# FM interaction kernel: planner's DMA timing model, where the linear bias enters, and how the first group's weight sums are built

A Trainium2 kernel in Tile, reviewed for correctness before it was run.

## The reference

~~~python
import numpy as np
import jax
import jax.numpy as jnp
def _softmax(x, axis=-1):
    return jax.nn.softmax(x, axis=axis)
def _gelu(x):
    return jax.nn.gelu(x, approximate=True)
def _silu(x):
    return jax.nn.silu(x)
def _sigmoid(x):
    return jax.nn.sigmoid(x)
def _layernorm(x, axis=-1, eps=1e-5):
    m = jnp.mean(x, axis=axis, keepdims=True)
    v = jnp.var(x, axis=axis, keepdims=True)
    return (x - m) / jnp.sqrt(v + eps)
def _scatter_add(tgt, idx, src, axis=0):
    return tgt.at[idx].add(src)
def _segment_sum(src, seg, n):
    return jax.ops.segment_sum(src, seg, n)
kernel_name = 'mk_rec_standalone_d1_rec_572006'
def setup_inputs(seed: int = 0):
    np.random.seed(seed)
    _w = jnp.asarray
    def _rec_inputs():
        import jax
        import jax.numpy as jnp
        _rk = jax.random.key(seed)
        r_x = -0.000520686 + 1.00062 * jax.random.normal(jax.random.fold_in(_rk, 1), (1024, 512), jnp.float32)
        return r_x
    r_x = _rec_inputs()
    def _L0_rec_setup():
        import jax, jax.numpy as jnp
        import numpy as np
        FEATURE_SIZE = 512
        MODEL_SIZE = 512
        EMBEDDING_SIZE = 64
        BATCH = 4096
        key = jax.random.key(seed)
        k_x, k_w, k_lw, k_lb = jax.random.split(key, 4)
        x = jax.random.normal(k_x, (BATCH, FEATURE_SIZE), dtype=jnp.float32)
        weight = jax.random.uniform(k_w, (EMBEDDING_SIZE, FEATURE_SIZE, MODEL_SIZE), dtype=jnp.float32)
        bound = 1.0 / np.sqrt(FEATURE_SIZE)
        lin_w = jax.random.uniform(k_lw, (MODEL_SIZE, FEATURE_SIZE), dtype=jnp.float32, minval=-bound, maxval=bound)
        lin_b = jax.random.uniform(k_lb, (MODEL_SIZE,), dtype=jnp.float32, minval=-bound, maxval=bound)
        return {'x': x, 'weight': weight, 'lin_w': lin_w, 'lin_b': lin_b}
    _L0_rec_all = _L0_rec_setup()
    _L0_rec_in = {k: v for k, v in _L0_rec_all.items() if k in ('weight', 'lin_w', 'lin_b', )}
    del _L0_rec_all
    return {
        "r_x": r_x,
        "L0_rec_weight": _L0_rec_in["weight"],
        "L0_rec_lin_w": _L0_rec_in["lin_w"],
        "L0_rec_lin_b": _L0_rec_in["lin_b"],
    }
def reference(r_x, L0_rec_weight, L0_rec_lin_w, L0_rec_lin_b):
    import jax
    import jax.numpy as jnp
    def _L0_rec_ref(x, weight, lin_w, lin_b):
        import jax, jax.numpy as jnp
        import numpy as np
        FEATURE_SIZE = 512
        MODEL_SIZE = 512
        EMBEDDING_SIZE = 64
        BATCH = 4096
        out_lin = x @ lin_w.T + lin_b
        xv = jnp.einsum('bf,efm->bem', x, weight)
        zp = jnp.einsum('bf,efm->bem', jnp.square(x), jnp.square(weight))
        interaction = 0.5 * jnp.sum(jnp.square(xv) - zp, axis=1)
        return out_lin + interaction
    y = _L0_rec_ref(r_x, L0_rec_weight, L0_rec_lin_w, L0_rec_lin_b)
    return y
~~~

## The kernel before

This version passed the check below.

~~~python
import heapq
from collections import defaultdict
from contextlib import ExitStack
from types import SimpleNamespace
import concourse.bass as bass
import concourse.tile as tile
from concourse import mybir
from concourse.bass import ts
from concourse._compat import with_exitstack
F32 = mybir.dt.float32
AF = mybir.ActivationFunctionType
ALU = mybir.AluOpType
AX = mybir.AxisListType
P = 128
G = 2
ORDER = (1, 6, 2, 7, 5, 4, 3)
SLOT = {1: 0, 7: 1, 2: 2, 4: 3, 5: 4, 6: 5, 3: 6}
PLACE = {5: -6, 3: -2, 1: 0, 6: 3, 2: 4, 7: 6, 4: 9}
PE, DVE, ACT, POOL, SP = "PE", "DVE", "ACT", "POOL", "SP"
class Plan:
    HOP = 0.3
    def __init__(self):
        self.ops = []
        self.writer = {}
        self.readers = defaultdict(list)
    def add(self, costs, emit, reads=(), writes=(), key=None, land=0.0, both=False):
        op = SimpleNamespace(
            n=len(self.ops), costs=costs, emit=emit, key=key, land=land,
            deps=set(), succ=[], latest=None, end=None, both=both,
        )
        for r in reads:
            if r in self.writer:
                op.deps.add(self.writer[r])
        for w in writes:
            op.deps.update(self.readers[w])
            if w in self.writer:
                op.deps.add(self.writer[w])
        for r in reads:
            self.readers[r].append(op.n)
        for w in writes:
            self.writer[w], self.readers[w] = op.n, []
        op.deps.discard(op.n)
        self.ops.append(op)
    def order(self):
        ops = self.ops
        chain = sorted((o for o in ops if o.key is not None), key=lambda o: o.key)
        t = 0.0
        for o in chain:
            o.latest = t
            t += o.costs[PE]
        for o in reversed(ops):
            for d in o.deps:
                ops[d].succ.append(o.n)
        waiting = [len(o.succ) for o in ops]
        stack = [o for o in ops if not o.succ]
        while stack:
            o = stack.pop()
            latest = t if o.latest is None else o.latest
            cost = min(o.costs.values()) + o.land + self.HOP
            for x in o.succ:
                latest = min(latest, ops[x].latest - cost)
            o.latest = latest
            for d in o.deps:
                waiting[d] -= 1
                if not waiting[d]:
                    stack.append(ops[d])
        left = [len(o.deps) for o in ops]
        pending = {e: set() for e in (PE, ACT, DVE, POOL, SP)}
        free = dict.fromkeys(pending, 0.0)
        running = dict.fromkeys(pending)
        times = [self.HOP]
        done, late, nxt = [], 0.0, 0
        def release(o):
            for e in o.costs:
                pending[e].add(o.n)
        def ready(o):
            return max([0.0] + [ops[d].end for d in o.deps]) + self.HOP
        def longer(e, by):
            free[e] += by
            running[e].end += by
            heapq.heappush(times, free[e])
            heapq.heappush(times, running[e].end + self.HOP)
        for o in ops:
            if not left[o.n]:
                release(o)
        def pick(e, now):
            if e == PE:
                if nxt < len(chain):
                    o = chain[nxt]
                    if not left[o.n] and ready(o) <= now + 1e-6:
                        return o
                return None
            at = {n: ready(ops[n]) for n in pending[e]}
            for n in sorted((n for n in at if at[n] <= now + 1e-6),
                            key=lambda n: (ops[n].latest, n)):
                o = ops[n]
                until = now + o.costs[e]
                if not any(
                    now + 1e-6 < at[u] < until - 0.2
                    and ops[u].latest < o.latest
                    and ops[u].latest + late < until + 0.1
                    for u in at
                ):
                    return o
            return None
        while len(done) < len(ops):
            now = heapq.heappop(times)
            moved = True
            while moved:
                moved = False
                for e in pending:
                    if free[e] > now + 1e-6:
                        continue
                    o = pick(e, now)
                    if o is None:
                        continue
                    moved = True
                    if e == PE:
                        nxt += 1
                        late = max(late, now - o.latest)
                    cost = o.costs[e]
                    if e == DVE and o.both and free[POOL] > now + 0.1:
                        over = free[POOL] - now
                        cost += 0.9 * over
                        longer(POOL, 0.35 * over)
                    elif e == POOL and free[DVE] > now + 0.1 and running[DVE].both:
                        over = free[DVE] - now
                        cost += 0.5 * over
                        longer(DVE, 0.9 * over)
                    free[e] = now + cost
                    running[e] = o
                    o.end = free[e] + o.land
                    heapq.heappush(times, free[e])
                    heapq.heappush(times, o.end + self.HOP)
                    for f in o.costs:
                        pending[f].discard(o.n)
                    done.append((o, e))
                    for x in o.succ:
                        left[x] -= 1
                        if not left[x]:
                            release(ops[x])
        return done
@with_exitstack
def kernel_body(
    ctx: ExitStack,
    tc: tile.TileContext,
    xT: bass.AP,
    weight: bass.AP,
    lin_wT: bass.AP,
    lin_b: bass.AP,
    out: bass.AP,
):
    nc = tc.nc
    NG, NQ, _, NCB, KH, N = weight.shape
    B = xT.shape[1]
    M = out.shape[1]
    NB = B // P
    NK = 2 * KH
    MG = M // NG
    MI = MG // 4
    E = N // MI
    H = B // 2
    Q = B // 4
    sb = ctx.enter_context(tc.tile_pool(name="sb", bufs=1))
    dram = ctx.enter_context(
        tc.tile_pool(name="dram", bufs=1, space=bass.MemoryType.DRAM)
    )
    ps = ctx.enter_context(
        tc.tile_pool(name="ps", bufs=1, space=bass.MemoryType.PSUM)
    )
    ctx.enter_context(tc.manual_schedule())
    buf = {}
    def make(name, shape, pool=sb):
        buf[name] = pool.tile(shape, F32, tag=name, name=name)
        return name
    def ring(tag, n, shape, pool=sb):
        names = [make(f"{tag}_{i}", shape, pool) for i in range(n)]
        state = [0]
        def take():
            state[0] += 1
            return names[(state[0] - 1) % n]
        return take
    half = [P, 2, N]
    x_all = sb.tile([P, 7, 7, Q], F32, tag="x_all", name="x_all")
    for i in range(1, 8):
        buf[f"X{i}"] = x_all[:, i - 1]
    for q in ("w11", "w12", "w21", "w22a", "w22b", "T1", "T2"):
        make(q, [P, 2, 2, N])
    for pos in range(4):
        make(f"oa{pos}", half)
        make(f"ob{pos}", half)
    t_ring = {k: ring(f"t{k}", 2, [P, N]) for k in range(1, 5)}
    p5_ring, p53_ring = ring("p5", 3, half), ring("p53", 3, half)
    c_ring, wsq_ring = ring("c", 3, half), ring("wsq", 2, half)
    make("b1", [P, G, N], ps)
    make("b3", [P, G, N], ps)
    b2_ring = ring("b2", 2, [P, G, N], ps)
    acc_ring = ring("acc", 2, [P, NB, MG])
    w2_sum = sb.tile([P, NK, M], F32, tag="w2_sum", name="w2_sum")
    bias = buf["t4_1"]
    acc_dram = dram.tile([P, NB, M], F32, tag="accd", name="accd")
    lin_dram = dram.tile([P, NB, M], F32, tag="lind", name="lind")
    plan = Plan()
    engines = {DVE: nc.vector, POOL: nc.gpsimd}
    PAIR = 1.72
    def two_input(engine, o, a, b, sub, size=1024):
        costs = {DVE: 0.08 + 1.06 * size / 1024, POOL: 0.14 + 2.19 * size / 1024}
        def emit(e):
            f = engines[e].tensor_sub if sub else engines[e].tensor_add
            f(o, a, b)
        return {engine: costs[engine]}, emit
    def whole(o, a, b, psum=False):
        costs, emit = two_input(DVE if psum else POOL, buf[o], buf[a], buf[b], False)
        plan.add(costs, emit, (a, b), (o,))
    def act(o, i, func, reads, writes, cost=1.04):
        def emit(_):
            if func is None:
                nc.scalar.copy(o, i)
            else:
                nc.scalar.activation(o, i, func)
        plan.add({ACT: cost}, emit, reads, writes)
    def reduce(o, i, reads, writes):
        plan.add(
            {DVE: 1.14},
            lambda _: nc.vector.tensor_reduce(
                o, i.rearrange("p a (m e) -> p a m e", e=E), axis=AX.X, op=ALU.add
            ),
            reads, writes,
        )
    def dma(o, i, reads, writes, cost=2.4, land=1.5, queue=nc.sync):
        plan.add({SP: cost}, lambda _: queue.dma_start(o, i), reads, writes, land=land)
    x_src = xT.rearrange("(p k) b -> p k b", k=NK)
    lw_src = lin_wT.rearrange("(p k) m -> p k m", k=NK)
    def landing(name, at):
        plan.add({SP: 0.0}, None, (), (name,), land=at)
    for k in range(NK):
        q, r = divmod(k, KH)
        x0, x1, l = f"oa{q}", f"oa{2 + q}", f"ob{q}"
        nc.sync.dma_start(buf[x0][:, r, :], x_src[:, k, ts(0, H)])
        nc.scalar.dma_start(buf[l][:, r, :], lw_src[:, k, :])
        nc.sync.dma_start(buf[x1][:, r, :], x_src[:, k, ts(1, H)])
        for name in (x0, l, x1):
            landing((name, r), 4.3 + 2.6 * k)
    nc.gpsimd.dma_start(bias, lin_b.partition_broadcast(P))
    landing("first loads", 9.0)
    zero = buf["t1_0"]
    nc.vector.memset(zero, 0.0)
    for j in range(2):
        nc.tensor.matmul(
            buf["b1"][:, j, :], zero[:, 0:P], zero, start=True, stop=True
        )
    plan.add({PE: 4.0}, None, (), ("b1",), key=-2000)
    lin_banks = ["b3", "b1", "b2_0", "b2_1"]
    for k in range(NK):
        q, r = divmod(k, KH)
        for g, bank in enumerate(lin_banks):
            h = g // 2
            late = k == NK - 1 and g == 3
            def emit(_, k=k, q=q, r=r, g=g, h=h, bank=bank):
                for j in range(G):
                    nc.tensor.matmul(
                        buf[bank][:, j, :],
                        buf[f"oa{2 * h + q}"][:, r, ts((g * G + j) % (NB // 2), P)],
                        buf[f"ob{q}"][:, r, :],
                        start=(k == 0),
                        stop=(k == NK - 1),
                    )
            plan.add({PE: PAIR}, emit, ((f"oa{2 * h + q}", r), (f"ob{q}", r)),
                     (bank,), key=PLACE[5] + 0.5 if late else -1000 + 4 * k + g)
    for g, bank in enumerate(lin_banks):
        o = ("ob2", "ob3", "c_0", "c_1")[g]
        for j in range(G):
            costs, emit = two_input(DVE, buf[o][:, j, :], buf[bank][:, j, :], bias, False, 512)
            plan.add(costs, emit, (bank, "t4_1"), ((o, j),))
        dma(lin_dram[:, ts(g, G), :], buf[o], ((o, 0), (o, 1)), (o,))
    def block4(i):
        return buf[f"X{i}"][:, 0:4, :].rearrange("p (k q) b -> p k (q b)", k=2)
    a_buf = {"A11": "oa0", "A12": "oa1", "A21": "oa2", "A22": "oa3"}
    def a_parts(*names):
        return tuple((a_buf[n], r) for n in names if n in a_buf for r in range(KH)) + tuple(
            n for n in names if n not in a_buf
        )
    def a_ap(n):
        return buf[a_buf[n]] if n in a_buf else block4(int(n[1]))
    for i, n in ((1, "A11"), (2, "A12"), (4, "A22")):
        act(block4(i), a_ap(n), None, a_parts(n), (f"X{i}",))
    def x_sum(writes, o, a, b, kind, reads, size):
        if kind != "-a - b":
            costs, emit = two_input(DVE, o, a, b, kind == "a - b", size)
        else:
            costs = two_input(DVE, o, a, b, True, size)[0]
            def emit(_):
                nc.vector.scalar_tensor_tensor(o, a, -1.0, b, ALU.mult, ALU.subtract)
        plan.add(costs, emit, reads, writes, both=True)
    for i, a, b, kind in (
        (5, "A22", "A21", "a - b"),
        (6, "X5", "A11", "-a - b"),
        (7, "A11", "A21", "a - b"),
        (3, "X6", "A12", "-a - b"),
    ):
        x_sum((f"X{i}",), block4(i), a_ap(a), a_ap(b), kind, a_parts(a, b), 1024)
    for lo, hi in ((0, 1), (1, 7)):
        a11, a21, a12, a22, s1, s2, s4 = (x_all[:, lo:hi, s, :] for s in range(7))
        names = tuple(f"X{i + 1}" for i in range(lo, hi))
        for o, a, b, kind in (
            (s1, a21, a22, "a + b"),
            (s2, s1, a11, "a - b"),
            (s4, a12, s2, "a - b"),
            (a21, a11, a21, "a - b"),
        ):
            x_sum(names, o, a, b, kind, names, Q * (hi - lo))
    for n in a_buf.values():
        plan.add({SP: 0.0}, None, (), (n,) + tuple((n, r) for r in range(KH)))
    for n in ("ob0", "ob1", "ob2", "ob3", "c_0", "c_1"):
        plan.add({SP: 0.0}, None, (), (n, (n, 0), (n, 1)))
    QUAD = ("w11", "w12", "w21", "w22")
    def w(g, q):
        return q + "ab"[g % 2] if q == "w22" else q
    def load(g, q):
        n = w(g, QUAD[q])
        dma(buf[n], weight[g, q], ("first loads",), (n,), 4.8)
    def load_more(n, src, reads=()):
        plan.add(
            {POOL: 1.0},
            lambda _: nc.gpsimd.dma_start(buf[n], src, accum_op=ALU.add),
            (n,) + reads, (n,), land=8.0,
        )
    def outer_sum(g, which):
        if which < 3:
            n = f"T{which}"
            dma(buf[n], weight[g, 0], ("first loads",), (n,), 4.8)
            for q in (1, 3)[:which]:
                load_more(n, weight[g, q])
        elif which == 3:
            load_more("w12", weight[g, 3])
        else:
            load_more("w21", buf["T2"], ("T2",))
    def w_squares(g, q):
        row, col = divmod(QUAD.index(q), 2)
        for c in range(NCB):
            n, sq = w(g, q), wsq_ring()
            act(buf[sq], buf[n][:, c], AF.Square, (n,), (sq,), 1.07)
            m = g * MG + (2 * col + c) * MI
            reduce(w2_sum[:, ts(row, KH), m:m + MI], buf[sq], (sq,), (("w2", row, m),))
    def finish(g, i, n, pos):
        row, col = {2: (0, 0), 3: (0, 1), 4: (1, 0), 5: (1, 1)}[i]
        q, cc = divmod(pos, 2)
        b, m = (row * 2 + q) * G, (col * 2 + cc) * MI
        act(buf[n], buf[n], AF.Square, (n,), (n,), 1.07)
        reduce(buf[acc_name[g]][:, b:b + G, m:m + MI], buf[n], (n,), ((acc_name[g], i, pos),))
    ADDEND = {6: "oa", 2: "oa", 7: "ob", 4: "oa", 3: "ob"}
    TARGET = {1: "oa", 6: "ob", 2: "oa", 7: "oa", 4: "oa", 3: "ob"}
    RHS = {1: "w11", 2: "w21", 3: "w22", 4: "w21", 5: "T1", 6: "T2", 7: "w12"}
    acc_name = {}
    acc_parts = [(i, pos) for i in (2, 3, 4, 5) for pos in range(4)]
    def tree(s, g, i):
        r = w(g, RHS[i])
        b11, b21, b12, b22 = (buf[r][:, c, k, :] for c in range(NCB) for k in range(KH))
        t = {k: t_ring[k]() for k in range(1, 5)}
        for k, a, b, reads in (
            (1, b12, b11, (r,)),
            (2, b22, buf[t[1]], (r, t[1])),
            (3, b22, b12, (r,)),
            (4, b21, buf[t[2]], (r, t[2])),
        ):
            costs, emit = two_input(POOL, buf[t[k]], a, b, True, 512)
            plan.add(costs, emit, reads, (t[k],))
        rhs = {
            1: (b11, r), 2: (b21, r), 3: (b22, r), 4: (buf[t[4]], t[4]),
            5: (buf[t[1]], t[1]), 6: (buf[t[2]], t[2]), 7: (buf[t[3]], t[3]),
        }
        def product(p, b, first):
            op, name = rhs[p]
            def emit(_):
                for j in range(G):
                    nc.tensor.matmul(
                        buf[b][:, j, :], buf[f"X{i}"][:, SLOT[p], ts(j, P)], op,
                        start=first, stop=True, skip_group_check=True,
                    )
            plan.add({PE: PAIR}, emit, (name, f"X{i}", b), (b,), key=7 * s + PLACE[p])
        def copy(o, b):
            act(buf[o], buf[b], None, (b,), (o,))
        def target(pos):
            return f"{TARGET[i]}{pos}"
        def early(pos):
            return pos == 3 and i in (2, 7, 4, 3)
        def outer_psum(b, pos):
            if i == 1:
                copy(f"oa{pos}", b)
            elif i == 5:
                o = c_ring()
                whole(o, f"oa{pos}", b, psum=True)
                whole(f"ob{pos}", f"ob{pos}", b, psum=True)
                finish(g, i, o, pos)
            else:
                o = target(pos)
                whole(o, b, f"{ADDEND[i]}{pos}", psum=True)
                if i in (2, 4, 3):
                    finish(g, i, o, pos)
        def outer_sbuf(b, p, pos):
            if i == 1:
                whole(f"oa{pos}", b, p, psum=True)
            elif i == 5:
                o = c_ring()
                whole(p, b, p, psum=True)
                whole(o, f"oa{pos}", p)
                whole(f"ob{pos}", f"ob{pos}", p)
                finish(g, i, o, pos)
            else:
                a, o = f"{ADDEND[i]}{pos}", target(pos)
                if early(pos):
                    whole(o, b, p, psum=True)
                else:
                    z = p if o == a else o
                    whole(z, b, p, psum=True)
                    whole(o, z, a)
                if i in (2, 4, 3):
                    finish(g, i, o, pos)
        b2, p5, p53 = b2_ring(), p5_ring(), p53_ring()
        product(5, "b3", True)
        if early(3):
            whole(p5, "b3", f"{ADDEND[i]}3", psum=True)
        else:
            copy(p5, "b3")
        product(3, "b3", False)
        copy(p53, "b3")
        product(1, "b1", True)
        copy(b2, "b1")
        product(6, b2, False)
        outer_sbuf(b2, p53, 1)
        product(2, "b1", False)
        outer_psum("b1", 0)
        product(7, b2, False)
        outer_sbuf(b2, p5, 3)
        product(4, b2, False)
        outer_psum(b2, 2)
    for g in range(NG):
        acc_name[g] = acc_ring()
        load(g, 0)
        outer_sum(g, 2)
        for q in (1, 2, 3):
            load(g, q)
        outer_sum(g, 1)
        w_squares(g, "w12")
        for idx, i in enumerate(ORDER):
            if i == 1:
                w_squares(g, "w11")
            if i == 2:
                w_squares(g, "w21")
            if i == 7:
                outer_sum(g, 3)
            if i == 4:
                outer_sum(g, 4)
            if i == 5:
                w_squares(g, "w22")
            tree(7 * g + idx, g, i)
        if g + 1 < NG:
            names = tuple((acc_name[g], *k) for k in acc_parts)
            dma(acc_dram[:, :, ts(g, MG)], buf[acc_name[g]], names, names + (("accd", g),))
    for n in ("w11", "w12", "w21", "T1", "T2", w(NG, "w22")):
        for c in range(2):
            buf[n, c] = buf[n][:, c]
        plan.add({SP: 0.0}, None, (), (n, (n, 0), (n, 1)))
    xe = {(h, q): (("w11", "w12")[h], q) for h in range(2) for q in range(2)}
    last = acc_name[NG - 1]
    edge = M - MG
    acc_all = tuple((n, c) for n in ("T2", w(NG, "w22")) for c in range(2))
    lin_all = tuple((n, c) for n in ("w21", "T1") for c in range(2))
    for (h, q), n in xe.items():
        dma(buf[n], x_src[:, ts(q, KH), ts(h, H)], (), (n,))
    for g in range(NB // G):
        n, a = lin_all[g], acc_all[g]
        dma(buf[a][:, :, 0:edge], acc_dram[:, ts(g, G), 0:edge],
            tuple(("accd", x) for x in range(NG - 1)), (a,))
        dma(buf[n], lin_dram[:, ts(g, G), :], (), (n,))
    for n in xe.values():
        plan.add(
            {DVE: 1.24},
            lambda _, x=buf[n]: nc.vector.scalar_tensor_tensor(
                x, x, -0.5, x, ALU.mult, ALU.mult
            ),
            (n,), (n,),
        )
    def add_acc(g, lo, hi, a, reads):
        l = buf[lin_all[g]][:, :, lo:hi]
        plan.add(
            {DVE: 0.15 + 1.09 * (hi - lo) / N},
            lambda _: nc.vector.scalar_tensor_tensor(l, a, 0.5, l, ALU.mult, ALU.add),
            reads + (lin_all[g],), (lin_all[g],),
        )
    for g in range(NB // G):
        add_acc(g, 0, edge, buf[acc_all[g]][:, :, 0:edge], (acc_all[g],))
    for g in range(NB // G):
        rows = {0: (2, 3), 1: (4, 5)}[g // 2]
        reads = tuple((last, i, 2 * (g % 2) + c) for i in rows for c in range(2))
        add_acc(g, edge, M, buf[last][:, ts(g, G), :], reads)
    out_dst = out.rearrange("(n p) m -> p n m", p=P)
    last_key = 7 * (7 * NG - 1) + PLACE[4]
    w2_parts = tuple(("w2", row, m * MI) for row in range(2) for m in range(M // MI))
    for g, bank in enumerate(("b3", "b1", "b2_0", "b2_1")):
        o = acc_all[g]
        h = g // 2
        for j in range(G):
            def emit(_, bank=bank, g=g, h=h, j=j):
                for k in range(NK):
                    nc.tensor.matmul(
                        buf[bank][:, j, :],
                        buf[xe[h, k // KH]][:, k % KH, ts((g * G + j) % (NB // 2), P)],
                        w2_sum[:, k, :],
                        start=(k == 0), stop=(k == NK - 1),
                    )
            plan.add({PE: 2 * PAIR}, emit, (xe[h, 0], xe[h, 1]) + w2_parts,
                     ((bank, j),) + ((bank,) if j == 0 else ()),
                     key=last_key - 0.5 if (g, j) == (0, 0) else last_key + 1 + 2 * g + j)
            costs, emit = two_input(
                DVE, buf[o][:, j, :], buf[bank][:, j, :], buf[lin_all[g]][:, j, :], False, 512
            )
            plan.add(costs, emit, ((bank, j), lin_all[g], o), ((o, "out", j),))
            dma(out_dst[:, g * G + j, :], buf[o][:, j, :], ((o, "out", j),), ())
    for op, engine in plan.order():
        if op.emit:
            op.emit(engine)
def kernel(r_x, L0_rec_weight, L0_rec_lin_w, L0_rec_lin_b):
    import numpy as np
    import concourse.bacc as bacc
    from concourse.bass_utils import run_bass_kernel_spmd
    w = np.asarray(L0_rec_weight)
    n_e, n_f, n_m = w.shape
    p, n_k, width = 128, n_f // 128, 512
    m_in = width // n_e
    groups = n_m // (4 * m_in)
    w = w.reshape(n_e, p, 2, n_k // 2, groups, 2, 2, m_in).transpose(4, 2, 5, 1, 6, 3, 7, 0)
    arrays = {
        "xT": np.ascontiguousarray(np.asarray(r_x).T),
        "weight": np.ascontiguousarray(w).reshape(groups, 4, p, 2, n_k // 2, width),
        "lin_wT": np.ascontiguousarray(np.asarray(L0_rec_lin_w).T),
        "lin_b": np.ascontiguousarray(L0_rec_lin_b),
    }
    nc = bacc.Bacc("TRN2", target_bir_lowering=False, num_devices=1)
    args = [
        nc.dram_tensor(n, a.shape, F32, kind="ExternalInput").ap()
        for n, a in arrays.items()
    ]
    shape = (arrays["xT"].shape[1], arrays["lin_wT"].shape[1])
    args.append(nc.dram_tensor("out", shape, F32, kind="ExternalOutput").ap())
    with tile.TileContext(nc) as tc:
        kernel_body(tc, *args)
    r = run_bass_kernel_spmd(nc, [arrays], core_ids=[0])
    return r.results[0]["out"]
~~~

## The change

The change gives the static planner a better DMA model. Each transfer has a short issue cost, time on a shared wire and a landing delay, and the SP queue holds a transfer until 50 µs before its deadline. The early bias load is dropped, so the linear term leaves PSUM by a plain ScalarE copy and goes to DRAM. At the end the bias is broadcast into the result buffers and the spilled linear term is added by an accumulating DMA. For the first group, T1 and T2 are computed on VectorE from weights already loaded, instead of by accumulating DMAs.

~~~diff
--- before.py
+++ after.py
@@ -18,15 +18,17 @@
 PLACE = {5: -6, 3: -2, 1: 0, 6: 3, 2: 4, 7: 6, 4: 9}
 PE, DVE, ACT, POOL, SP = "PE", "DVE", "ACT", "POOL", "SP"
 class Plan:
     HOP = 0.3
+    AHEAD = 50.0
     def __init__(self):
         self.ops = []
         self.writer = {}
         self.readers = defaultdict(list)
-    def add(self, costs, emit, reads=(), writes=(), key=None, land=0.0, both=False):
+    def add(self, costs, emit, reads=(), writes=(), key=None, land=0.0,
+            move=0.0, both=False):
         op = SimpleNamespace(
-            n=len(self.ops), costs=costs, emit=emit, key=key, land=land,
+            n=len(self.ops), costs=costs, emit=emit, key=key, land=land, move=move,
             deps=set(), succ=[], latest=None, end=None, both=both,
         )
         for r in reads:
             if r in self.writer:
@@ -55,9 +57,9 @@
         stack = [o for o in ops if not o.succ]
         while stack:
             o = stack.pop()
             latest = t if o.latest is None else o.latest
-            cost = min(o.costs.values()) + o.land + self.HOP
+            cost = min(o.costs.values()) + o.move + o.land + self.HOP
             for x in o.succ:
                 latest = min(latest, ops[x].latest - cost)
             o.latest = latest
             for d in o.deps:
@@ -68,9 +70,9 @@
         pending = {e: set() for e in (PE, ACT, DVE, POOL, SP)}
         free = dict.fromkeys(pending, 0.0)
         running = dict.fromkeys(pending)
         times = [self.HOP]
-        done, late, nxt = [], 0.0, 0
+        done, late, nxt, wire = [], 0.0, 0, 9.0
         def release(o):
             for e in o.costs:
                 pending[e].add(o.n)
         def ready(o):
@@ -93,8 +95,11 @@
             at = {n: ready(ops[n]) for n in pending[e]}
             for n in sorted((n for n in at if at[n] <= now + 1e-6),
                             key=lambda n: (ops[n].latest, n)):
                 o = ops[n]
+                if e == SP and o.latest - self.AHEAD > now + 1e-6:
+                    heapq.heappush(times, o.latest - self.AHEAD)
+                    return None
                 until = now + o.costs[e]
                 if not any(
                     now + 1e-6 < at[u] < until - 0.2
                     and ops[u].latest < o.latest
@@ -129,8 +134,11 @@
                         longer(DVE, 0.9 * over)
                     free[e] = now + cost
                     running[e] = o
                     o.end = free[e] + o.land
+                    if o.move:
+                        wire = max(wire, free[e]) + o.move
+                        o.end = wire + o.land
                     heapq.heappush(times, free[e])
                     heapq.heappush(times, o.end + self.HOP)
                     for f in o.costs:
                         pending[f].discard(o.n)
@@ -196,9 +204,8 @@
     make("b3", [P, G, N], ps)
     b2_ring = ring("b2", 2, [P, G, N], ps)
     acc_ring = ring("acc", 2, [P, NB, MG])
     w2_sum = sb.tile([P, NK, M], F32, tag="w2_sum", name="w2_sum")
-    bias = buf["t4_1"]
     acc_dram = dram.tile([P, NB, M], F32, tag="accd", name="accd")
     lin_dram = dram.tile([P, NB, M], F32, tag="lind", name="lind")
     plan = Plan()
     engines = {DVE: nc.vector, POOL: nc.gpsimd}
@@ -226,10 +233,10 @@
                 o, i.rearrange("p a (m e) -> p a m e", e=E), axis=AX.X, op=ALU.add
             ),
             reads, writes,
         )
-    def dma(o, i, reads, writes, cost=2.4, land=1.5, queue=nc.sync):
-        plan.add({SP: cost}, lambda _: queue.dma_start(o, i), reads, writes, land=land)
+    def dma(o, i, reads, writes, move=1.75):
+        plan.add({SP: 0.45}, lambda _: nc.sync.dma_start(o, i), reads, writes, land=2.0, move=move)
     x_src = xT.rearrange("(p k) b -> p k b", k=NK)
     lw_src = lin_wT.rearrange("(p k) m -> p k m", k=NK)
     def landing(name, at):
         plan.add({SP: 0.0}, None, (), (name,), land=at)
@@ -240,10 +247,8 @@
         nc.scalar.dma_start(buf[l][:, r, :], lw_src[:, k, :])
         nc.sync.dma_start(buf[x1][:, r, :], x_src[:, k, ts(1, H)])
         for name in (x0, l, x1):
             landing((name, r), 4.3 + 2.6 * k)
-    nc.gpsimd.dma_start(bias, lin_b.partition_broadcast(P))
-    landing("first loads", 9.0)
     zero = buf["t1_0"]
     nc.vector.memset(zero, 0.0)
     for j in range(2):
         nc.tensor.matmul(
@@ -268,12 +273,10 @@
             plan.add({PE: PAIR}, emit, ((f"oa{2 * h + q}", r), (f"ob{q}", r)),
                      (bank,), key=PLACE[5] + 0.5 if late else -1000 + 4 * k + g)
     for g, bank in enumerate(lin_banks):
         o = ("ob2", "ob3", "c_0", "c_1")[g]
-        for j in range(G):
-            costs, emit = two_input(DVE, buf[o][:, j, :], buf[bank][:, j, :], bias, False, 512)
-            plan.add(costs, emit, (bank, "t4_1"), ((o, j),))
-        dma(lin_dram[:, ts(g, G), :], buf[o], ((o, 0), (o, 1)), (o,))
+        act(buf[o], buf[bank], None, (bank,), (o,))
+        dma(lin_dram[:, ts(g, G), :], buf[o], (o,), (("lind", g),))
     def block4(i):
         return buf[f"X{i}"][:, 0:4, :].rearrange("p (k q) b -> p k (q b)", k=2)
     a_buf = {"A11": "oa0", "A12": "oa1", "A21": "oa2", "A22": "oa3"}
     def a_parts(*names):
@@ -310,26 +313,31 @@
         ):
             x_sum(names, o, a, b, kind, names, Q * (hi - lo))
     for n in a_buf.values():
         plan.add({SP: 0.0}, None, (), (n,) + tuple((n, r) for r in range(KH)))
-    for n in ("ob0", "ob1", "ob2", "ob3", "c_0", "c_1"):
+    for n in ("ob0", "ob1"):
         plan.add({SP: 0.0}, None, (), (n, (n, 0), (n, 1)))
     QUAD = ("w11", "w12", "w21", "w22")
     def w(g, q):
         return q + "ab"[g % 2] if q == "w22" else q
     def load(g, q):
         n = w(g, QUAD[q])
-        dma(buf[n], weight[g, q], ("first loads",), (n,), 4.8)
+        dma(buf[n], weight[g, q], (), (n,), 3.5)
     def load_more(n, src, reads=()):
         plan.add(
-            {POOL: 1.0},
+            {POOL: 0.9},
             lambda _: nc.gpsimd.dma_start(buf[n], src, accum_op=ALU.add),
-            (n,) + reads, (n,), land=8.0,
+            (n,) + reads, (n,), land=2.5, move=5.5,
         )
     def outer_sum(g, which):
-        if which < 3:
+        if g == 0 and which < 3:
+            o, a, b = (("T1", "w11", "w12"), ("T2", "w22a", "T1"))[which - 1]
+            for c in range(NCB):
+                costs, emit = two_input(DVE, buf[o][:, c], buf[a][:, c], buf[b][:, c], False)
+                plan.add(costs, emit, (a, b), (o,), both=True)
+        elif which < 3:
             n = f"T{which}"
-            dma(buf[n], weight[g, 0], ("first loads",), (n,), 4.8)
+            dma(buf[n], weight[g, 0], (), (n,), 3.5)
             for q in (1, 3)[:which]:
                 load_more(n, weight[g, q])
         elif which == 3:
             load_more("w12", weight[g, 3])
@@ -435,13 +443,12 @@
         product(4, b2, False)
         outer_psum(b2, 2)
     for g in range(NG):
         acc_name[g] = acc_ring()
-        load(g, 0)
-        outer_sum(g, 2)
-        for q in (1, 2, 3):
+        for q in range(4):
             load(g, q)
         outer_sum(g, 1)
+        outer_sum(g, 2)
         w_squares(g, "w12")
         for idx, i in enumerate(ORDER):
             if i == 1:
                 w_squares(g, "w11")
@@ -471,9 +478,11 @@
     for g in range(NB // G):
         n, a = lin_all[g], acc_all[g]
         dma(buf[a][:, :, 0:edge], acc_dram[:, ts(g, G), 0:edge],
             tuple(("accd", x) for x in range(NG - 1)), (a,))
-        dma(buf[n], lin_dram[:, ts(g, G), :], (), (n,))
+        for j in range(G):
+            dma(buf[n][:, j, :], lin_b.partition_broadcast(P), (), ((n, "bias", j),), 1.0)
+        load_more(n, lin_dram[:, ts(g, G), :], (("lind", g), (n, "bias", 0), (n, "bias", 1)))
     for n in xe.values():
         plan.add(
             {DVE: 1.24},
             lambda _, x=buf[n]: nc.vector.scalar_tensor_tensor(
~~~

## The check

The check is the build for the chip, then a run in the instruction-level simulator with its race detector on. The run must end, and the outputs must be finite and agree with the reference within bounds. The ways it can end:

A. it passes
B. a data race: two accesses to the same memory (SBUF, PSUM or DRAM) that nothing orders, a PSUM bank conflict among them
C. a semaphore race: a wait that different increments can meet, or an increment or clear that is not ordered with a wait and can change what the wait sees
D. deadlock or hang: instructions wait on each other for ever, whether the build finds the cycle, the simulator stops, or the run times out
E. NaN or inf turns up in an output or on the way
F. wrong values: finite, but they differ from the reference by more than the check allows
G. a read of memory that was never written or still holds another tile's data, or an access out of bounds
H. the build refuses the kernel: no space, an operand or instruction that the hardware rules do not allow, or a check of the builder such as low-precision accumulation
I. the chip stops the program with an error

## The review, before the run

`manual_schedule()` issues instructions in the order `plan.order()` returns. Tile then synchronises real accesses in that order. Missing semaphores are therefore not the main risk. The main risk is an operation whose `reads`/`writes` keys omit a real hazard, because the planner may then emit it on the wrong side of its neighbours.

**Checked and found safe**
- Linear spill: `act(buf[o], buf[bank], None, (bank,), (o,))` is followed by a DMA that reads `(o,)` and writes `("lind", g)`. Later writers of `ob2`, `ob3`, `c_0` and `c_1` find that DMA in `readers[o]`, so dropping their markers is harmless.
- PSUM banks: product 5 on `b3` and product 1 on `b1` wait for the ScalarE copy through the bank key. The late `b2_1` matmul keeps its place in the PE chain.
- First-group sums: T1 = w11+w12 and T2 = w22a+T1 match the old DMA sums, and `w(0,"w22")` is `w22a`. All four loads are planned first. The later `load_more("w12", …)` waits for these readers.
- `bias` no longer borrows `t4_1`, and nothing else refers to it.
- Planner progress: the SP hold pushes `o.latest - self.AHEAD` onto `times` before returning None. `wire` changes `o.end` before it is pushed. No stall is visible.
- Accumulation stays on `nc.gpsimd`, which the Trainium skill's DMA page requires. Shapes are [128,2,512] on both sides, and `lin_dram` is written before it is read through `("lind", g)`.

**Least trusted place: the bias broadcast at the end**

`dma(buf[n][:, j, :], lin_b.partition_broadcast(P), (), ((n, "bias", j),), 1.0)` has no reads. Its only write key is new, for example `(("w21",0),"bias",0)`. The markers that retire the weight buffers write `(n, (n,0), (n,1))`, and no key links the two. The old line wrote `(n,)` and so waited for the marker. The new transfer has an empty `deps` set and is released at time zero, although its target is `w21` or `T1`, which hold live weights. Only AHEAD holds it back.

Its issue time, with T the sum of PE chain costs:
- The output add has latest T−0.91, the edge `add_acc` T−1.43 and the large `add_acc` T−2.9.
- `load_more` costs 0.9+5.5+2.5+0.3 = 9.2, so its latest is T−12.1.
- The bias DMA costs 0.45+1.0+2.0+0.3 = 3.75, so its latest is T−15.85.
- SP may therefore issue it from T−65.85. All eight are out about 4 µs later.

The last uses of those buffers, in the stall-free chain:
- Seven final operations of 3.44 follow the last product.
- The last tree but one (i=4, RHS `w21`) runs product 2 at key 7L−3. Eight more products and the early final operation follow it before those seven, so it starts near T−43. Its product 3 starts near T−53.
- Tree i=5 (RHS `T1`) runs product 2 near T−55.

The simulated PE can only be later than this chain, which widens the gap. The bias writes are therefore emitted before the last group's trees 5 and 4 have finished reading `T1` and `w21`. Tile faithfully preserves that wrong order. The eight transfers cover all of both buffers, so later subtractions and matmuls read bias values (about ±0.044) as weights.

If `load_more("w21", buf["T2"], …)` is emitted after the bias, T2 also leaks into the linear result.

**Effect:** columns 480..511, the last group, get a wrong interaction term. That term is of order thousands, so no reasonable tolerance hides it. The bytes have all been written and are finite, so neither NaN nor an unwritten read appears. Each access is ordered by Tile, so the race detector has nothing to report.

**Chances:** A 7%, B 2%, C 1%, D 2%, E 1%, F 84%, G 1%, H 2%, I 0%.

Forecast: F

## The result

The version gave wrong values.

~~~text
output 0 (1024, 512): relative error 2.177e+00 (under 2e-2 is asked for); farthest at (537, 488): 1044176.125 for -1424.880859375
~~~

## The repair

A later version passed the same check. Against the failing version:

~~~diff
--- before.py
+++ after.py
@@ -480,8 +480,8 @@
         dma(buf[a][:, :, 0:edge], acc_dram[:, ts(g, G), 0:edge],
             tuple(("accd", x) for x in range(NG - 1)), (a,))
         for j in range(G):
-            dma(buf[n][:, j, :], lin_b.partition_broadcast(P), (), ((n, "bias", j),), 1.0)
-        load_more(n, lin_dram[:, ts(g, G), :], (("lind", g), (n, "bias", 0), (n, "bias", 1)))
+            dma(buf[n][:, j, :], lin_b.partition_broadcast(P), (), (n,), 1.0)
+        load_more(n, lin_dram[:, ts(g, G), :], (("lind", g),))
     for n in xe.values():
         plan.add(
             {DVE: 1.24},
~~~

## Why

**The fault.** The last section fills the result buffers with the bias by

`dma(buf[n][:, j, :], lin_b.partition_broadcast(P), (), ((n, "bias", j),), 1.0)`

Here `n` is one of `("w21", 0)`, `("w21", 1)`, `("T1", 0)`, `("T1", 1)`, so the target is memory of the weight buffers `w21` and `T1`. `Plan.add` builds `deps` only from keys. The reads are empty, and `(n, "bias", j)` has no earlier writer or reader, so `deps` is empty. The marker that retires the weight buffers writes `(n, (n, 0), (n, 1))`, and nothing makes the transfer wait for it.

**How it comes about.** The transfer is released at the start, and beyond its turn among SP's other work only the hold `o.latest - self.AHEAD` delays it. With T the sum of the PE chain costs, the planner gives it latest T−15.85, so SP may issue it from T−65.85. In the stall-free chain, tree 4 of the last group (RHS `w21`) issues its direct product 2 near T−43, and tree 5 (RHS `T1`) issues its own near T−55. A PE that runs late widens the gap. The bias transfers can thus be emitted ahead of those reads. Tile synchronises the instructions in the order it is given them, so the reads wait for the bias and then use it as weights. Every access is ordered and every value is finite, so only the comparison objects.

**The reported point.** Row 537 is block 4. Column 488 is 15·32+8, in the last trip of the group loop (`g` = 15). In `finish`, `b` = 4 gives row 1, q 0, and the column offset 8 gives col 0, cc 1. That is `i` = 4, `pos` = 1, the output of tree 4, whose RHS is `w21`. Tree 5 writes a `c` buffer and `ob`, while tree 4 adds `oa`, so weights misread from `T1` cannot reach this point. An error of this size came through `w21`.

The printed 1044176 needs a root-mean-square product near 181 over the 64 embeddings. The reference inputs give about 13. The outer scheme relies on cancellation: after tree 7, `oa` holds −A22·T2 + A21·w11, and only tree 4's A22·(w21+T2) removes the first term. A damaged `w21` can leave such terms uncancelled. These outer terms alone have a root-mean-square near 27 over all rows, so 181 probably also needs terms left by the inner scheme of tree 4, whose products mix direct parts of `w21` with differences taken from it and cancel in the same way.

**The repair.** `(n,)` in place of `((n, "bias", j),)` makes each bias transfer depend on the marker, and so on every planned reader and writer of the weight buffer. The second transfer (j = 1) depends on the first through the same key. `load_more` already reads `(n,)`, so it follows both. This cures the missing dependency and does not merely quiet the check.

Dropping `(n, "bias", 0)` and `(n, "bias", 1)` from the reads is tidying. `add` ignores read keys that have no writer, so the change of write key alone should suffice (not run alone).

The new cost model, `AHEAD`, the first-group sums on VectorE and the ScalarE copies of the linear term stand unchanged in the passing version. `AHEAD` affects when the stray write is issued, but it did not create the missing edge.

**Not settled.** The message does not show which reads of `w21` saw the bias, nor whether the T2 accumulation ran before or after it. It does not show whether `T1` was also read damaged. The exact figure 1044176 has not been derived.

## On a chip

Yes. The bias write stands before at least some reads of `w21` in the emitted order and the semaphores enforce that order, so a chip would compute the same kind of wrong values with no error raised. This rests on the planner code and on how Tile orders accesses; no chip run is shown.

## The review in hindsight

The review was right. The deciding step was to set the new key `(("w21",0),"bias",0)` beside the markers' `(n, (n,0), (n,1))` and conclude: "The new transfer has an empty `deps` set and is released at time zero". It then turned the missing edge into times, T−65.85 for the write against T−43 and T−55 for the reads. That showed the hold does not keep the write out of harm's way. It also placed the damage in columns 480..511, and the reported column is 488. It ruled out a race because Tile orders whatever order it is given.

One small flaw: "That term is of order thousands" sizes the correct term, not the error. The reported value is about a million; terms that should cancel no longer do, though the figure has not been derived. Following `finish` would also have separated the effects: `w21` damage in tree 4 reaches that tree's output, and `T1` damage in tree 5 reaches the outputs of trees 5 and 3.

## What to carry to other kernels

Where a hand-written planner orders instructions by symbolic keys, check every new operation's keys against the memory it really touches, above all when a buffer is reused under a new name. A write key that no earlier operation has used gives its operation nothing to wait for. A framework that then synchronises real accesses will faithfully keep a wrong order, so neither the race detector nor a NaN need show it. A deadline-based hold is not an ordering: the operation needs a dependency on the last use of the buffer. Comparing the release time with that use helps to predict whether the plan is already wrong.
